# A change to a kernel

A Trainium2 kernel in Tile for eight cores. Each change is traced through the code before it is run; then its result is given, and at the end why.

## The inputs

From the reference program:

~~~python
kernel_name = 'mk_adaln_d1_jaxref_r8_c0a7a7'
~~~

The reference program's inputs, by name, type and shape, before any split over the cores:

~~~text
L0_attn_qkv: bfloat16 [4, 512, 256]
L0_attn_in_proj: bfloat16 [768, 256]
L0_attn_in_proj_bias: bfloat16 [768]
L0_attn_out_w: bfloat16 [256, 256]
L0_attn_out_b: bfloat16 [256]
L0_attn_alibi_slopes: bfloat16 [16]
L0_ffn_gate_w: bfloat16 [8, 256]
L0_ffn_w1: bfloat16 [704, 256]
L0_ffn_w3: bfloat16 [704, 256]
L0_ffn_w2: bfloat16 [256, 704]
L0_ffn_a1: bfloat16 [8, 16, 256]
L0_ffn_b1: bfloat16 [8, 704, 16]
L0_ffn_a3: bfloat16 [8, 16, 256]
L0_ffn_b3: bfloat16 [8, 704, 16]
L0_ffn_a2: bfloat16 [8, 16, 704]
L0_ffn_b2: bfloat16 [8, 256, 16]
L0_c: bfloat16 [4, 256]
L0_wmod: bfloat16 [256, 1536]
~~~

## The kernel

This version passes the check below.

~~~python
import ml_dtypes
import numpy as np
from concourse import bass, mybir
F = mybir.dt.float32
B = mybir.dt.bfloat16
U = mybir.dt.uint32
ALU = mybir.AluOpType
AF = mybir.ActivationFunctionType
NEG = -1.0e30
NWARM = 13
W1, W2, W4, W5, W6 = 2, 2, 2, 15, 8
def input_shard_spec():
    return {
        "L0_attn_qkv": (("core_a", "core_b"), None, None),
        "L0_c": (("core_a", "core_b"), None),
    }
def _bf(a):
    return np.ascontiguousarray(a).astype(ml_dtypes.bfloat16)
def _tables():
    i = np.arange(128)
    kq = np.zeros((2, 36, 768), np.float32)
    aug = np.zeros((36, 2, 16, 32), np.float32)
    order = ((0, 1, 3, 2), (1, 0, 2, 3))
    for h in range(2):
        kq[h, 0, :] = 1.0
        for s in range(4):
            kq[h, 32, s * 128 : s * 128 + 128] = 128 * order[h][s]
            kq[h, 33, s * 128 : s * 128 + 128] = i
            if s % 2 == 0:
                q0 = 512 + s * 64
                kq[h, 32, q0 : q0 + 128] = 128 * order[h][s]
                kq[h, 33, q0 : q0 + 128] = i
        kq[h, 34, 512:640] = 1.0
        kq[h, 35, 512:768] = 1.0
        if h == 0:
            kq[h, 34, 128:256] = NEG
        else:
            kq[h, 35, 384:512] = NEG
    aug[32, 0, :, 18] = -1.0
    aug[33, 0, :, 19] = -1.0
    aug[32, 1, :, 16] = 1.0
    aug[33, 1, :, 17] = 1.0
    aug[34, :, :, 20] = 1.0
    aug[35, :, :, 21] = 1.0
    eidx = np.broadcast_to((np.arange(128) // 16).astype(np.float32)[None, :], (128, 128))
    ones_eo = np.zeros((128, 2, 32), np.float32)
    ones_eo[:, 0, :16] = 1.0
    ones_eo[:, 1, 16:] = 1.0
    sel = np.zeros((128, 2, 128), np.float32)
    hi = np.float32(_bf(np.float32(1e-10)))
    for p in range(2):
        sel[16 * p :: 32, p, :] = hi
        sel[16 * p + 1 :: 32, p, :] = np.float32(1e-10) - hi
    tab = np.concatenate([eidx, ones_eo.reshape(128, 64), sel.reshape(128, 256)], axis=1)
    return _bf(kq), _bf(aug.reshape(36, 1024)), _bf(tab)
def kernel(tc, ins, outs):
    with tc.sbuf_pool(name="sb", bufs=1) as sb, tc.sbuf_pool(name="wk", bufs=2) as wk, tc.psum_pool(
        name="ps", bufs=1
    ) as ps:
        with tc.manual_schedule():
            _body(tc, ins, outs, sb, wk, ps)
def _body(tc, ins, outs, sb, wk, ps):
    nc = tc.nc
    out = outs[0]
    x = ins["L0_attn_qkv"]
    in_proj = ins["L0_attn_in_proj"]
    pbias = ins["L0_attn_in_proj_bias"]
    out_w = ins["L0_attn_out_w"]
    out_b = ins["L0_attn_out_b"]
    slopes = ins["L0_attn_alibi_slopes"]
    gate_w = ins["L0_ffn_gate_w"]
    w1, w3, w2 = ins["L0_ffn_w1"], ins["L0_ffn_w3"], ins["L0_ffn_w2"]
    a1, b1 = ins["L0_ffn_a1"], ins["L0_ffn_b1"]
    a3, b3 = ins["L0_ffn_a3"], ins["L0_ffn_b3"]
    a2, b2 = ins["L0_ffn_a2"], ins["L0_ffn_b2"]
    cin, wmod = ins["L0_c"], ins["L0_wmod"]
    kq_np, aug_np, tab_np = _tables()
    kq_d = nc.inline_tensor(kq_np, name="kq_tab")
    aug_d = nc.inline_tensor(aug_np, name="aug_tab")
    tab_d = nc.inline_tensor(tab_np, name="misc_tab")
    PE, ACT, DVE, POOL = nc.tensor, nc.scalar, nc.vector, nc.gpsimd
    nm = [0]
    def b2t(shape, dt=F):
        nm[0] += 1
        return ps.tile(shape, dt, name=f"pb{nm[0]}", tag="b2", bufs=3)
    def b1t(shape, dt=F):
        nm[0] += 1
        return ps.tile(shape, dt, name=f"pa{nm[0]}", tag="b1", bufs=2)
    def T(shape, name, dt=B):
        return sb.tile(shape, dt, name=name)
    def mm(o, lhsT, rhs, start, stop):
        PE.matmul(o, lhsT=lhsT, rhs=rhs, start=start, stop=stop, skip_group_check=True)
    xt = T([128, 4, 256], "xt")
    kq = T([128, 768], "kq")
    augt = T([128, 2, 16, 32], "augt")
    ipn = T([128, 6, 256], "ipn")
    wvT = T([128, 2, 256], "wvT")
    wp = T([128, 2, 2, 16, 32], "wp")
    vp = T([128, 4, 8, 96], "vp")
    zero = T([128, 512], "zero")
    epsc = T([128, 1], "epsc", F)
    ident = T([128, 128], "ident")
    identf = T([128, 128], "identf", F)
    caus = T([128, 128], "caus")
    DVE.memset(zero[:], 0.0)
    DVE.memset(epsc[:], 1e-5)
    DVE.memset(wp[:], 0.0)
    DVE.memset(vp[:], 0.0)
    hh = nc.sync.partition_id() % 2
    xv = x[0].rearrange("(a i) d -> a i d", i=128)
    for s, tix in enumerate((hh, 1 - hh, 3 - hh, 2 + hh)):
        nc.sync.dma_start(out=xt[:, s], in_=xv[bass.ds(tix, 1)][0])
    ACT.dma_start(out=ipn[:], in_=in_proj.rearrange("(b p) d -> p b d", p=128))
    c_col = T([128, 2], "c_col")
    ACT.dma_start(out=c_col[:], in_=cin[0].rearrange("(k p) -> p k", p=128))
    wm = T([128, 2, 1536], "wm")
    wmv = wmod.rearrange("(k p) n -> p k n", p=128)
    ACT.preload_act_table_set("natural_log_exp_and_others")
    ACT.dma_start(out=wm[:, :, 0:512], in_=wmv[:, :, 0:512])
    POOL.affine_select(
        out=ident[:], in_=zero[:, 0:128], compare_op=ALU.not_equal, fill=1.0, base=0,
        pattern=[[-1, 128]], channel_multiplier=1,
    )
    POOL.memset(augt[:], 0.0)
    POOL.memset(kq[:], 0.0)
    POOL.dma_start(out=augt[0:36].rearrange("p a b c -> p (a b c)"), in_=aug_d[:, :])
    prow = T([1, 768], "prow")
    srow = T([1, 16], "srow")
    orow = T([1, 256], "orow")
    POOL.dma_start(out=prow[:], in_=pbias[None, :])
    POOL.dma_start(out=srow[:], in_=slopes[None, :])
    vb = T([128, 256], "vb")
    POOL.dma_start(out=vb[:], in_=pbias[None, 512:768].to_broadcast([128, 256]))
    nc.sync.dma_start(out=kq[0:36, :], in_=kq_d[bass.ds(hh, 1)][0])
    POOL.affine_select(
        out=caus[:], in_=zero[:, 0:128], compare_op=ALU.is_ge, fill=NEG, base=0,
        pattern=[[1, 128]], channel_multiplier=-1,
    )
    tab = T([128, 448], "tab")
    nc.sync.dma_start(out=tab[:], in_=tab_d[:, :])
    nc.sync.dma_start(out=wm[:, :, 512:1536], in_=wmv[:, :, 512:1536])
    bn_ = {}
    for nme, bt in (("b1", b1), ("b3", b3)):
        bn_[nme] = T([64, 8, 11, 16], nme + "n")
        nc.sync.dma_start(out=bn_[nme][:], in_=bt.rearrange("e (p c) r -> p e c r", c=11))
    b2n = T([64, 8, 4, 16], "b2n")
    nc.sync.dma_start(out=b2n[:], in_=b2.rearrange("e (p c) r -> p e c r", c=4))
    gwn = T([8, 256], "gwn")
    nc.sync.dma_start(out=orow[:], in_=out_b[None, :])
    nc.sync.dma_start(out=gwn[:], in_=gate_w[:, :])
    owT = T([128, 2, 256], "owT")
    w1T = T([128, 2, 704], "w1T")
    w3T = T([128, 2, 704], "w3T")
    a1T = T([128, 2, 128], "a1T")
    a3T = T([128, 2, 128], "a3T")
    w2T = T([128, 6, 256], "w2T")
    a2T = T([128, 6, 128], "a2T")
    FS = [min(f * 128, 576) for f in range(6)]
    for c in range(2):
        nc.sync.dma_start(out=owT[:, c, :], in_=out_w[:, c * 128 : (c + 1) * 128], transpose=True)
    for c in range(2):
        nc.sync.dma_start(out=w1T[:, c, :], in_=w1[:, c * 128 : (c + 1) * 128], transpose=True)
        nc.sync.dma_start(out=w3T[:, c, :], in_=w3[:, c * 128 : (c + 1) * 128], transpose=True)
    for c in range(2):
        for a, aT in ((a1, a1T), (a3, a3T)):
            nc.sync.dma_start(
                out=aT[:, c, :], in_=a.rearrange("e r d -> (e r) d")[:, c * 128 : (c + 1) * 128], transpose=True
            )
    for f, f0 in enumerate(FS):
        nc.sync.dma_start(out=w2T[:, f, :], in_=w2[:, f0 : f0 + 128], transpose=True)
        nc.sync.dma_start(
            out=a2T[:, f, :], in_=a2.rearrange("e r f -> (e r) f")[:, f0 : f0 + 128], transpose=True
        )
    av_ = augt[0:1].rearrange("p s (par a) x -> p s par a x", par=2)
    for s, c0 in ((0, 16), (1, 18)):
        for k in range(2):
            POOL.tensor_scalar(
                av_[:, s, :, :, c0 + k], srow[:].rearrange("p (a par) -> p par a", par=2), 4.0, None, ALU.mult
            )
    for s in range(2):
        POOL.tensor_copy(
            av_[:, s, :, :, 0:16],
            prow[:, s * 256 : s * 256 + 256].rearrange("p (a par d) -> p par a d", par=2, d=16),
        )
    def warm(n, w=512):
        wu = b2t([128, 512])
        for _ in range(n):
            mm(wu[:, 0:w], zero[:, 0:128], zero[:, 0:w], True, True)
    warm(NWARM)
    en = T([128, 2], "en", F)
    rs = T([128, 2], "rs", F)
    sc = T([128, 2], "sc")
    scb = T([128, 2, 128], "scb")
    st = T([128, 4, 6], "st", F)
    mv = T([128, 4, 2], "mv", F)
    lnv = T([128, 4], "lnv", F)
    rstd = T([128, 4], "rstd", F)
    xn = T([128, 4, 256], "xn")
    modc = T([128, 8], "modc", F)
    def mod_cols(dst0, m0):
        p = b1t([128, 4])
        for m in range(2):
            for c in range(2):
                for k in range(2):
                    o = (m0 + m) * 256 + c * 128
                    mm(p[:, m * 2 + c : m * 2 + c + 1], wm[:, k, o : o + 128], sc[:, k : k + 1], k == 0, k == 1)
        DVE.tensor_copy(modc[:, dst0 : dst0 + 2], p[:, 0:2])
        DVE.tensor_scalar(modc[:, dst0 + 2 : dst0 + 4], p[:, 2:4], 1.0, None, ALU.add)
    def stats(k):
        DVE.bn_stats(st[:, k, :], xt[:, k, :])
        DVE.bn_aggr(mv[:, k, :], st[:, k, :])
    def rstds(k0):
        ACT.activation(lnv[:, k0 : k0 + 2], mv[:, k0 : k0 + 2, 1], AF.Ln, bias=epsc[:])
        ACT.activation(rstd[:, k0 : k0 + 2], lnv[:, k0 : k0 + 2], AF.Exp, scale=-0.5)
    def xnorm(k):
        DVE.tensor_scalar(xn[:, k, :], xt[:, k, :], mv[:, k, 0:1], rstd[:, k : k + 1], ALU.subtract, ALU.mult)
    pw = b1t([128, 2, 512], B)
    for c in range(2):
        for b_ in range(4):
            PE.transpose(pw[:, c, b_ * 128 : b_ * 128 + 128], ipn[:, b_, c * 128 : c * 128 + 128], ident[:])
    pv = b1t([128, 2, 256], B)
    for c in range(2):
        for b_ in range(2):
            PE.transpose(pv[:, c, b_ * 128 : b_ * 128 + 128], ipn[:, 4 + b_, c * 128 : c * 128 + 128], ident[:])
    def wpcopy(eng, c, s_):
        eng(
            wp[:, c, s_].rearrange("p (par a) x -> p par a x", par=2)[:, :, :, 0:16],
            pw[:, c, s_ * 256 : s_ * 256 + 256].rearrange("p (a par d) -> p par a d", par=2, d=16),
        )
    ACT.activation(en[:], c_col[:], AF.Exp, scale=-1.0)
    stats(0)
    stats(1)
    rstds(0)
    DVE.tensor_scalar(en[:], en[:], 1.0, None, ALU.add)
    stats(2)
    DVE.reciprocal(rs[:], en[:])
    stats(3)
    rstds(2)
    DVE.tensor_tensor(out=sc[:], in0=rs[:], in1=c_col[:], op=ALU.mult)
    xnorm(0)
    xnorm(1)
    for s_ in (1, 0):
        wpcopy(ACT.copy, 0, s_)
        wpcopy(ACT.copy, 1, s_)
    xnorm(2)
    xnorm(3)
    ACT.copy(wvT[:], pv[:])
    kqT = T([128, 4, 768], "kqT")
    kT, qT = kqT[:, :, 0:512], kqT[:, :, 512:768]
    hT = T([128, 2, 512], "hT")
    hq = hT[:].rearrange("p c (t o i) -> p c t o i", t=2, o=2)
    GO = [0, 1, 2, 3]
    KQ = {}
    def kq_aug(g):
        KQ[g] = b2t([128, 2, 512])
        ws = slice(g * 4, g * 4 + 4)
        mm(KQ[g][:, 0], augt[:, 1, ws, :].rearrange("p a x -> p (a x)"), kq[:, 0:512], True, False)
        mm(KQ[g][:, 1, 0:256], augt[:, 0, ws, :].rearrange("p a x -> p (a x)"), kq[:, 512:768], True, False)
    for g in (0, 2, 1):
        kq_aug(g)
    mod_cols(0, 0)
    pT = [b1t([128, 512], B) for _ in range(2)]
    for k in range(4):
        for c in range(2):
            PE.transpose(pT[c][:, k * 128 : (k + 1) * 128], xn[:, k, c * 128 : (c + 1) * 128], ident[:])
    DVE.tensor_scalar(hT[:, 0, :], pT[0][:], modc[:, 2:3], modc[:, 0:1], ALU.mult, ALU.add)
    ACT.activation(hT[:, 1, :], pT[1][:], AF.Identity, scale=modc[:, 3:4], bias=modc[:, 1:2])
    def kqv(gi, g):
        ws = slice(g * 4, g * 4 + 4)
        p, p2 = KQ[g][:, 0], KQ[g][:, 1, 0:256]
        for c in range(2):
            mm(p, wp[:, c, 1, ws, :].rearrange("p a x -> p (a x)"), hT[:, c, :], False, c == 1)
        for c in range(2):
            mm(p2, wp[:, c, 0, ws, :].rearrange("p a x -> p (a x)"), hq[:, c, :, 0, :], False, c == 1)
        (ACT.copy if gi % 2 == 0 else DVE.tensor_copy)(
            kqT[:, g, :], KQ[g][:].rearrange("p a x -> p (a x)")[:, 0:768]
        )
    def vproj(t):
        p3 = b1t([128, 256])
        for c in range(2):
            mm(p3[:], hT[:, c, t * 128 : (t + 1) * 128], wvT[:, c, :], c == 0, c == 1)
        DVE.tensor_tensor(
            out=vp[:, t].rearrange("p a (two y) -> p a two y", y=48)[:, :, :, 0:16],
            in0=p3[:].rearrange("p (a two y) -> p a two y", two=2, y=16),
            in1=vb[:].rearrange("p (a two y) -> p a two y", two=2, y=16), op=ALU.add,
        )
    kqv(0, 0)
    kqv(1, 2)
    kq_aug(3)
    kqv(2, 1)
    kqv(3, 3)
    attT = T([128, 2, 256], "attT")
    hold = {}
    zsb = T([128, 2, 256], "zsb")
    def score(dst, u, e, par, kb, qs, start):
        G, jj = u
        j = 2 * jj + e
        mm(
            dst, kT[32 * j : 32 * j + 32, par * 2 + G, kb * 128 : (kb + 1) * 128],
            qT[32 * j : 32 * j + 32, par * 2 + G, qs], start, False,
        )
    def score_a(u, par):
        if par == 0:
            EA = wk.tile([128, 2, 2, 2, 256], B, name=f"EA{u[0]}{u[1]}", tag="EA", bufs=3)
            EC = wk.tile([128, 2, 2, 2, 128], B, name=f"EC{u[0]}{u[1]}", tag="EC", bufs=3)
            hold[u] = [EA, EC]
        A = b2t([128, 2, 2, 256])
        for kb in range(2):
            for e in range(2):
                score(A[:, e, kb, :], u, e, par, kb, slice(0, 256), kb == 0)
        for e in range(2):
            mm(A[:, e, 0, 0:128], ident[:], caus[:], False, True)
        ACT.activation(hold[u][0][:, par], A[:], AF.Exp, scale=0.25)
    def score_c(u):
        C = b2t([128, 2, 2, 2, 128])
        for par in range(2):
            for kb in range(2):
                for e in range(2):
                    score(C[:, e, par, kb, :], u, e, par, 2 + kb, slice(128, 256), par == 0 and kb == 0)
        for e in range(2):
            mm(C[:, e, :, 0, :], ident[:], caus[:].unsqueeze(1).to_broadcast([128, 2, 128]), False, True)
        return C
    def exp_c(u, C):
        ACT.activation(hold[u][1][:], C[:], AF.Exp, scale=0.25)
    def zsum(u):
        G, jj = u
        EA, EC = hold[u]
        for par in range(2):
            for kb in range(4):
                for e in range(2):
                    r = slice(64 * jj + 32 * e, 64 * jj + 32 * e + 32)
                    rhs = EA[:, par, e, kb, :] if kb < 2 else EC[:, e, par, kb - 2, :]
                    mm(
                        ZS[r, G, slice(0, 256) if kb < 2 else slice(128, 256)],
                        tab[:, 128 + 32 * par : 160 + 32 * par], rhs, G == 0 and par == 0 and kb == 0, False,
                    )
                    yield
    def zcopy(u):
        G, jj = u
        r = slice(64 * jj, 64 * jj + 64)
        ACT.copy(zsb[r, G, :], ZS[r, G, :])
    def zbc(u):
        G, jj = u
        p = b2t([128, 2, 2, 256])
        for par in range(2):
            for e in range(2):
                r = slice(64 * jj + 32 * e, 64 * jj + 32 * e + 32)
                mm(p[:, e, par, :], tab[r, 192 + 128 * par : 320 + 128 * par], zsb[r, G, :], par == 0, par == 1)
        cc = wk.tile([128, 2, 2, 256], B, name=f"cc{G}{jj}", tag="cc")
        (ACT.copy if u == U4[3] else DVE.tensor_copy)(cc[:], p[:])
        EA, EC = hold[G, jj]
        XA = wk.tile([128, 2, 2, 2, 256], B, name=f"XA{G}{jj}", tag="XA")
        XC = wk.tile([128, 2, 2, 2, 128], B, name=f"XC{G}{jj}", tag="XC")
        for par in range(2):
            DVE.tensor_tensor(
                out=XA[:, par], in0=EA[:, par], in1=cc[:, :, par, :].unsqueeze(2).to_broadcast([128, 2, 2, 256]),
                op=ALU.max,
            )
            DVE.tensor_tensor(
                out=XC[:, :, par], in0=EC[:, :, par],
                in1=cc[:, :, par, 128:256].unsqueeze(2).to_broadcast([128, 2, 2, 128]), op=ALU.max,
            )
        hold[G, jj] += [XA, XC, cc]
    def avs(u):
        G, jj = u
        EA, EC, XA, XC, cc = hold.pop((G, jj))
        for par in range(2):
            blk = slice(32 * par, 32 * par + 32)
            for kb in range(5):
                for e in range(2):
                    j = 2 * jj + e
                    r = slice(32 * j, 32 * j + 32)
                    if kb == 4:
                        mm(AV[r, G, 0:128], v23[:, G * 4 + j, blk], cc[:, e, par, 0:128], False, par == 1)
                        yield
                        continue
                    rx = XA[:, par, e, kb, :] if kb < 2 else XC[:, e, par, kb - 2, :]
                    mm(
                        AV[r, G, slice(0, 256) if kb < 2 else slice(128, 256)], vp[:, kb, G * 4 + j, blk], rx,
                        G == 0 and par == 0 and kb == 0, False,
                    )
                    yield
    def norm(G):
        lz = wk.tile([128, 256], F, name=f"lz{G}", tag="lz")
        rz = wk.tile([128, 256], F, name=f"rz{G}", tag="rz")
        ACT.activation(lz[:], ZS[:, G, :], AF.Ln)
        ACT.activation(rz[:], lz[:], AF.Exp, scale=-1.0)
        DVE.tensor_tensor(out=attT[:, G, :], in0=AV[:, G, :], in1=rz[:], op=ALU.mult)
    def run(*gens):
        gens = list(gens)
        while gens:
            for g_ in list(gens):
                for _ in range(2):
                    if next(g_, 0) == 0:
                        gens.remove(g_)
                        break
    U4 = [(0, 0), (1, 0), (0, 1), (1, 1)]
    score_a(U4[0], 0)
    score_a(U4[0], 1)
    warm(W1)
    vproj(0)
    vproj(1)
    Cn = score_c(U4[0])
    exp_c(U4[0], Cn)
    warm(W2)
    vproj(2)
    vproj(3)
    bT = {}
    bq = {}
    for nme in ("b1", "b3"):
        bq[nme] = T([64, 11, 8, 16], nme + "q")
        POOL.tensor_copy(bq[nme][:], bn_[nme][:].rearrange("p e c r -> p c e r"))
    b2q = T([64, 4, 8, 16], "b2q")
    POOL.tensor_copy(b2q[:], b2n[:].rearrange("p e c r -> p c e r"))
    v23 = T([128, 8, 96], "v23")
    POOL.tensor_tensor(out=v23[:], in0=vp[:, 2], in1=vp[:, 3], op=ALU.add)
    DVE.tensor_copy(scb[:], sc[:].unsqueeze(2).to_broadcast([128, 2, 128]))
    score_a(U4[1], 0)
    DVE.tensor_copy(identf[:], ident[:])
    gg = T([128, 2, 256], "gg", F)
    gs = T([128, 2, 256], "gs", F)
    p = b1t([128, 2, 256])
    for n, m in ((0, 2), (1, 5)):
        for k in range(2):
            mm(p[:, n], scb[:, k, :], wm[:, k, m * 256 : m * 256 + 256], n == 0 and k == 0, n == 1 and k == 1)
    DVE.tensor_copy(gs[:], p[:])
    mod_cols(4, 3)
    sg = T([128, 2, 256], "sg", F)
    raw = T([128, 2, 256], "raw", F)
    POOL.tensor_scalar(sg[:], gs[:], 0.0, 0.5, ALU.is_ge, ALU.subtract)
    POOL.tensor_tensor(out=raw[:], in0=gs[:], in1=sg[:], op=ALU.mult)
    POOL.tensor_scalar(raw[:], raw[:], 0.125, 4.0, ALU.max, ALU.mult)
    POOL.tensor_tensor(out=gg[:], in0=sg[:], in1=raw[:], op=ALU.mult)
    owg = T([128, 2, 256], "owg")
    org = T([1, 256], "org")
    POOL.tensor_tensor(
        out=owg[:], in0=owT[:], in1=gg[:, 0:1, :].to_broadcast([128, 2, 256]), op=ALU.mult
    )
    POOL.tensor_tensor(out=org[:], in0=orow[:], in1=gg[0:1, 0, :], op=ALU.mult)
    POOL.memset(w2T[0:64, 5, :], 0.0)
    POOL.memset(a2T[0:64, 5, :], 0.0)
    ZS = b1t([128, 2, 256])
    AV = b1t([128, 2, 256])
    for n, u in enumerate(U4):
        nxt = U4[n + 1] if n < 3 else None
        if nxt:
            score_a(nxt, 1)
        if n >= 2:
            run(avs(U4[n - 2]), zsum(u))
        else:
            run(zsum(u))
        if nxt:
            Cn = score_c(nxt)
        zcopy(u)
        if nxt:
            exp_c(nxt, Cn)
        zbc(u)
        if n < 2:
            score_a(U4[n + 2], 0)
        if n == 3:
            run(avs(U4[2]))
            norm(0)
    for nme in ("b1", "b3"):
        bT[nme] = T([128, 704], nme + "T")
        p = b2t([128, 11, 64], B)
        for c in range(11):
            PE.transpose(p[:, c, :], bq[nme][:, c].rearrange("p e r -> p (e r)"), ident[0:64, 0:64])
        ACT.copy(bT[nme][:].rearrange("p (i c) -> p i c", c=11), p[:].rearrange("p c i -> p i c"))
    b2r = T([128, 256], "b2r")
    gT = T([128, 2, 8], "gT", F)
    p = b2t([128, 272], B)
    for c in range(4):
        PE.transpose(p[:, c * 64 : c * 64 + 64], b2q[:, c].rearrange("p e r -> p (e r)"), ident[0:64, 0:64])
    for c in range(2):
        PE.transpose(p[:, 256 + 8 * c : 264 + 8 * c], gwn[:, c * 128 : (c + 1) * 128], ident[0:8, 0:8])
    ACT.copy(
        b2r[:].rearrange("p (i c) -> p i c", c=4), p[:, 0:256].rearrange("p (c i) -> p i c", c=4)
    )
    ACT.copy(gT[:], p[:, 256:272].rearrange("p (c e) -> p c e", c=2))
    w2g = T([128, 6, 256], "w2g")
    b2g = T([128, 256], "b2g")
    POOL.tensor_tensor(out=b2g[:], in0=b2r[:], in1=gg[:, 1, :], op=ALU.mult)
    POOL.tensor_tensor(
        out=w2g[:], in0=w2T[:], in1=gg[:, 1:2, :].to_broadcast([128, 6, 256]), op=ALU.mult
    )
    px = b2t([128, 2, 512])[:, :, 0:256]
    for t in range(2):
        mm(px[:, t], ident[:], xt[:, 2 * t, :], True, False)
        mm(px[:, t], kq[0:1, 0:128], org[:], False, False)
    run(avs(U4[3]))
    for t in range(2):
        mm(px[:, t], attT[:, 0, t * 128 : (t + 1) * 128], owg[:, 0, :], False, False)
    norm(1)
    warm(W4, 256)
    x2 = T([128, 2, 256], "x2", F)
    st2 = T([128, 2, 6], "st2", F)
    mv2 = T([128, 2, 2], "mv2", F)
    lnv2 = T([128, 2], "lnv2", F)
    rstd2 = T([128, 2], "rstd2", F)
    xn2 = T([128, 2, 256], "xn2", F)
    for t in range(2):
        mm(px[:, t], attT[:, 1, t * 128 : (t + 1) * 128], owg[:, 1, :], False, True)
    warm(W5, 256)
    for t in range(2):
        DVE.bn_stats(st2[:, t, :], px[:, t])
        DVE.bn_aggr(mv2[:, t, :], st2[:, t, :])
        ACT.activation(lnv2[:, t : t + 1], mv2[:, t, 1:2], AF.Ln, bias=epsc[:])
        ACT.activation(rstd2[:, t : t + 1], lnv2[:, t : t + 1], AF.Exp, scale=-0.5)
    ACT.preload_act_table(AF.Silu)
    h2f = T([128, 2, 256], "h2f", F)
    h2T = T([128, 2, 256], "h2T")
    hp = [b1t([128, 256]) for _ in range(2)]
    for t in range(2):
        DVE.tensor_scalar(xn2[:, t, :], px[:, t], mv2[:, t, 0:1], rstd2[:, t : t + 1], ALU.subtract, ALU.mult)
        for c in range(2):
            PE.transpose(hp[c][:, t * 128 : (t + 1) * 128], xn2[:, t, c * 128 : (c + 1) * 128], identf[:])
    DVE.tensor_scalar(h2f[:, 0, :], hp[0][:], modc[:, 6:7], modc[:, 4:5], ALU.mult, ALU.add)
    ACT.activation(h2f[:, 1, :], hp[1][:], AF.Identity, scale=modc[:, 7:8], bias=modc[:, 5:6])
    DVE.tensor_copy(h2T[:, 0, :], h2f[:, 0, :])
    ACT.copy(h2T[:, 1, :], h2f[:, 1, :])
    warm(W6, 256)
    ACT.copy(x2[:], px)
    P = {}
    def base(f):
        P[f] = b2t([128, 2, 512])
        for n, wt_ in enumerate((w1T, w3T)):
            for c in range(2):
                mm(
                    P[f][:, n, :], wt_[:, c, FS[f] : FS[f] + 128],
                    h2T[:, c, :].unsqueeze(1).to_broadcast([128, 2, 256]), c == 0, False,
                )
    pg = b1t([128, 2, 8])
    for t in range(2):
        for c in range(2):
            mm(pg[:, t, :], h2f[:, c, t * 128 : (t + 1) * 128], gT[:, c, :], c == 0, c == 1)
    zp = b1t([128, 2, 256])
    for n, aT in enumerate((a1T, a3T)):
        for c in range(2):
            mm(zp[:, n, :], aT[:, c, :], h2T[:, c, :], c == 0, c == 1)
    base(0)
    lg = T([128, 2, 8], "lg", F)
    mx = T([128, 2, 8], "mx", F)
    ix = T([128, 2, 8], "ix", U)
    ixf = T([128, 2, 2], "ixf", F)
    oh = T([128, 2, 2, 128], "oh")
    MT = T([128, 2, 256], "MT")
    dd = T([128, 2], "dd", F)
    th = T([128, 2], "th", F)
    rw = T([128, 2, 2], "rw", F)
    for t in range(2):
        DVE.max(mx[:, t, :], pg[:, t, :])
        DVE.max_index(ix[:, t, :], mx[:, t, :], pg[:, t, :])
    DVE.tensor_copy(ixf[:], ix[:, :, 0:2])
    pm = b1t([128, 2, 2, 128], B)
    for s in range(2):
        for t in range(2):
            DVE.tensor_scalar(oh[:, s, t, :], tab[:, 0:128], ixf[:, t, s : s + 1], 2.0, ALU.is_equal, ALU.mult)
            PE.transpose(pm[:, s, t, :], oh[:, s, t, :], ident[:])
    DVE.tensor_copy(MT[:], pm[:].rearrange("p s t i -> p s (t i)"))
    base(1)
    base(2)
    zm = T([128, 2, 2, 256], "zm")
    for n in range(2):
        DVE.tensor_tensor(
            out=zm[:, n], in0=zp[:, n, :].unsqueeze(1).to_broadcast([128, 2, 256]), in1=MT[:], op=ALU.mult
        )
    DVE.tensor_tensor(out=dd[:], in0=mx[:, :, 1], in1=mx[:, :, 0], op=ALU.subtract)
    ACT.activation(th[:], dd[:], AF.Tanh, scale=0.5)
    DVE.tensor_scalar(rw[:, 1, :], th[:], 0.5, 0.5, ALU.mult, ALU.add)
    DVE.tensor_scalar(rw[:, 0, :], th[:], -0.5, 0.5, ALU.mult, ALU.add)
    act = T([128, 6, 512], "act")
    z2p = b1t([128, 512])
    def fin(f):
        p = P.pop(f)
        for n, nme in enumerate(("b1", "b3")):
            mm(p[:, n, :], bT[nme][:, FS[f] : FS[f] + 128], zm[:, n].rearrange("p s t -> p (s t)"), False, True)
        sl = wk.tile([128, 512], B, name=f"sl{f}", tag="sl")
        ACT.activation(sl[:], p[:, 0, :], AF.Silu)
        DVE.tensor_tensor(out=act[:, f, :], in0=p[:, 1, :], in1=sl[:], op=ALU.mult)
    def low(f):
        mm(z2p[:], a2T[:, f, :], act[:, f, :], f == 0, f == 5)
    for step in ("F0", "F1", "B3", "F2", "B4", "L0", "F3", "B5", "L1", "F4", "L2", "F5", "L3", "L4", "L5"):
        {"F": fin, "B": base, "L": low}[step[0]](int(step[1]))
    z2 = T([128, 512], "z2")
    DVE.tensor_tensor(out=z2[:], in0=z2p[:], in1=MT[:].rearrange("p s t -> p (s t)"), op=ALU.mult)
    ob = [T([128, 256], f"ob{t}") for t in range(2)]
    every = [T([128, 8, 256], f"every{t}") for t in range(2)]
    with tc.collective(replica_groups=[list(range(8))], shared_outs=[e_[:] for e_ in every], sems=2) as cc_:
        for t in range(2):
            prev = x2[:, t, :]
            for s_ in range(2):
                y = b1t([128, 256])
                v = slice(s_ * 256 + t * 128, s_ * 256 + t * 128 + 128)
                for f in range(6):
                    mm(y[:], act[:, f, v], w2g[:, f, :], f == 0, False)
                mm(y[:], z2[:, v], b2g[:], False, True)
                dst = wk.tile([128, 256], F, name=f"t1{t}", tag="t1") if s_ == 0 else ob[t]
                DVE.scalar_tensor_tensor(
                    out=dst[:], in0=y[:], scalar=rw[:, s_, t : t + 1], in1=prev, op0=ALU.mult, op1=ALU.add
                )
                prev = dst[:]
            cc_.remote_dma_broadcast_einops(every[t][:], ob[t][:], remote_sem=cc_.sems[t], repeat="R p f -> S p R f")
        for t in range(2):
            cc_.wait_inc(cc_.sems[t], 16, acquire=[every[t][:]])
            for b in range(4):
                (nc.sync if b % 2 == 0 else nc.scalar).dma_start(
                    out=out[b].rearrange("(a i) d -> i a d", i=128)[:, t * 2 : t * 2 + 2, :],
                    in_=every[t][:, 2 * b : 2 * b + 2, :] if t == 0 else every[t][:, 2 * b : 2 * b + 2, :][:, ::-1, :],
                )
~~~

## The check

Each version is built for the chip and then run in the instruction-level simulator with its race detector on. The run must end, and the outputs must be finite and agree with the reference within bounds. A version can fail by a data race, a semaphore race, a deadlock, NaN or inf, wrong values, a read of memory that it has not written, or a refusal by the build. The simulator fills memory that was never written with NaN and refuses most reads of bytes that still belong to an earlier tile. Tile gives a tile its slot at its first write; tiles of one tag take their slots in the order in which the code first writes them, while other ready work may be reordered; a deadlock over slots is found when the kernel is built.

## Change 1, to the kernel above

~~~diff
--- before.py
+++ after.py
@@ -7,6 +7,11 @@
 ALU = mybir.AluOpType
 AF = mybir.ActivationFunctionType
 NEG = -1.0e30
+NEG2 = -1.0e18
+SAFE = 240.0
+AX = mybir.AxisListType
+ET = mybir.EngineType
+I = mybir.dt.int32
 NWARM = 13
 W1, W2, W4, W5, W6 = 2, 2, 2, 15, 8
 def input_shard_spec():
@@ -33,9 +38,9 @@
         kq[h, 34, 512:640] = 1.0
         kq[h, 35, 512:768] = 1.0
         if h == 0:
-            kq[h, 34, 128:256] = NEG
+            kq[h, 34, 128:256] = NEG2
         else:
-            kq[h, 35, 384:512] = NEG
+            kq[h, 35, 384:512] = NEG2
     aug[32, 0, :, 18] = -1.0
     aug[33, 0, :, 19] = -1.0
     aug[32, 1, :, 16] = 1.0
@@ -51,7 +56,10 @@
     for p in range(2):
         sel[16 * p :: 32, p, :] = hi
         sel[16 * p + 1 :: 32, p, :] = np.float32(1e-10) - hi
-    tab = np.concatenate([eidx, ones_eo.reshape(128, 64), sel.reshape(128, 256)], axis=1)
+    hsel = np.zeros((128, 4), np.float32)
+    for j in range(4):
+        hsel[32 * j : 32 * j + 16, j] = 1.0
+    tab = np.concatenate([eidx, ones_eo.reshape(128, 64), sel.reshape(128, 256), hsel], axis=1)
     return _bf(kq), _bf(aug.reshape(36, 1024)), _bf(tab)
 def kernel(tc, ins, outs):
     with tc.sbuf_pool(name="sb", bufs=1) as sb, tc.sbuf_pool(name="wk", bufs=2) as wk, tc.psum_pool(
@@ -80,7 +88,16 @@
     tab_d = nc.inline_tensor(tab_np, name="misc_tab")
     PE, ACT, DVE, POOL = nc.tensor, nc.scalar, nc.vector, nc.gpsimd
     nm = [0]
+    slow = {}
     def b2t(shape, dt=F):
+        if slow:
+            slow["n"] = slow["n"] + 1
+            v = slow["bufs"][slow["n"] % 2][:]
+            if len(shape) == 3:
+                return v.rearrange("p (a b) -> p a b", a=shape[1])
+            if len(shape) == 4:
+                return v.rearrange("p (a b c) -> p a b c", a=shape[1], b=shape[2])
+            return v.rearrange("p (a b c d) -> p a b c d", a=shape[1], b=shape[2], c=shape[3])
         nm[0] += 1
         return ps.tile(shape, dt, name=f"pb{nm[0]}", tag="b2", bufs=3)
     def b1t(shape, dt=F):
@@ -136,7 +153,7 @@
         out=caus[:], in_=zero[:, 0:128], compare_op=ALU.is_ge, fill=NEG, base=0,
         pattern=[[1, 128]], channel_multiplier=-1,
     )
-    tab = T([128, 448], "tab")
+    tab = T([128, 452], "tab")
     nc.sync.dma_start(out=tab[:], in_=tab_d[:, :])
     nc.sync.dma_start(out=wm[:, :, 512:1536], in_=wmv[:, :, 512:1536])
     bn_ = {}
@@ -291,6 +308,7 @@
     kqv(3, 3)
     attT = T([128, 2, 256], "attT")
     hold = {}
+    uid = [0]
     zsb = T([128, 2, 256], "zsb")
     def score(dst, u, e, par, kb, qs, start):
         G, jj = u
@@ -301,8 +319,9 @@
         )
     def score_a(u, par):
         if par == 0:
-            EA = wk.tile([128, 2, 2, 2, 256], B, name=f"EA{u[0]}{u[1]}", tag="EA", bufs=3)
-            EC = wk.tile([128, 2, 2, 2, 128], B, name=f"EC{u[0]}{u[1]}", tag="EC", bufs=3)
+            uid[0] += 1
+            EA = wk.tile([128, 2, 2, 2, 256], B, name=f"EA{uid[0]}", tag="EA", bufs=3)
+            EC = wk.tile([128, 2, 2, 2, 128], B, name=f"EC{uid[0]}", tag="EC", bufs=3)
             hold[u] = [EA, EC]
         A = b2t([128, 2, 2, 256])
         for kb in range(2):
@@ -310,6 +329,12 @@
                 score(A[:, e, kb, :], u, e, par, kb, slice(0, 256), kb == 0)
         for e in range(2):
             mm(A[:, e, 0, 0:128], ident[:], caus[:], False, True)
+        if slow:
+            for e in range(2):
+                i = (par * 2 + u[0]) * 4 + 2 * u[1] + e
+                for kb in range(2):
+                    for t in range(2):
+                        mm(A[:, e, kb, t * 128 : t * 128 + 128], slow["ones"][:], slow["dg"][:, t, i, :], False, True)
         ACT.activation(hold[u][0][:, par], A[:], AF.Exp, scale=0.25)
     def score_c(u):
         C = b2t([128, 2, 2, 2, 128])
@@ -319,6 +344,12 @@
                     score(C[:, e, par, kb, :], u, e, par, 2 + kb, slice(128, 256), par == 0 and kb == 0)
         for e in range(2):
             mm(C[:, e, :, 0, :], ident[:], caus[:].unsqueeze(1).to_broadcast([128, 2, 128]), False, True)
+        if slow:
+            for e in range(2):
+                for par in range(2):
+                    i = (par * 2 + u[0]) * 4 + 2 * u[1] + e
+                    for kb in range(2):
+                        mm(C[:, e, par, kb, :], slow["ones"][:], slow["dg"][:, 1, i, :], False, True)
         return C
     def exp_c(u, C):
         ACT.activation(hold[u][1][:], C[:], AF.Exp, scale=0.25)
@@ -341,16 +372,17 @@
         ACT.copy(zsb[r, G, :], ZS[r, G, :])
     def zbc(u):
         G, jj = u
+        uid[0] += 1
         p = b2t([128, 2, 2, 256])
         for par in range(2):
             for e in range(2):
                 r = slice(64 * jj + 32 * e, 64 * jj + 32 * e + 32)
                 mm(p[:, e, par, :], tab[r, 192 + 128 * par : 320 + 128 * par], zsb[r, G, :], par == 0, par == 1)
-        cc = wk.tile([128, 2, 2, 256], B, name=f"cc{G}{jj}", tag="cc")
+        cc = wk.tile([128, 2, 2, 256], B, name=f"cc{uid[0]}", tag="cc")
         (ACT.copy if u == U4[3] else DVE.tensor_copy)(cc[:], p[:])
         EA, EC = hold[G, jj]
-        XA = wk.tile([128, 2, 2, 2, 256], B, name=f"XA{G}{jj}", tag="XA")
-        XC = wk.tile([128, 2, 2, 2, 128], B, name=f"XC{G}{jj}", tag="XC")
+        XA = wk.tile([128, 2, 2, 2, 256], B, name=f"XA{uid[0]}", tag="XA")
+        XC = wk.tile([128, 2, 2, 2, 128], B, name=f"XC{uid[0]}", tag="XC")
         for par in range(2):
             DVE.tensor_tensor(
                 out=XA[:, par], in0=EA[:, par], in1=cc[:, :, par, :].unsqueeze(2).to_broadcast([128, 2, 2, 256]),
@@ -381,8 +413,9 @@
                     )
                     yield
     def norm(G):
-        lz = wk.tile([128, 256], F, name=f"lz{G}", tag="lz")
-        rz = wk.tile([128, 256], F, name=f"rz{G}", tag="rz")
+        uid[0] += 1
+        lz = wk.tile([128, 256], F, name=f"lz{uid[0]}", tag="lz")
+        rz = wk.tile([128, 256], F, name=f"rz{uid[0]}", tag="rz")
         ACT.activation(lz[:], ZS[:, G, :], AF.Ln)
         ACT.activation(rz[:], lz[:], AF.Exp, scale=-1.0)
         DVE.tensor_tensor(out=attT[:, G, :], in0=AV[:, G, :], in1=rz[:], op=ALU.mult)
@@ -412,6 +445,9 @@
         POOL.tensor_copy(bq[nme][:], bn_[nme][:].rearrange("p e c r -> p c e r"))
     b2q = T([64, 4, 8, 16], "b2q")
     POOL.tensor_copy(b2q[:], b2n[:].rearrange("p e c r -> p c e r"))
+    sq = T([128, 4, 768], "sq")
+    for g in GO:
+        POOL.tensor_tensor(out=sq[:, g], in0=kqT[:, g], in1=kqT[:, g], op=ALU.mult)
     v23 = T([128, 8, 96], "v23")
     POOL.tensor_tensor(out=v23[:], in0=vp[:, 2], in1=vp[:, 3], op=ALU.add)
     DVE.tensor_copy(scb[:], sc[:].unsqueeze(2).to_broadcast([128, 2, 128]))
@@ -454,10 +490,23 @@
         zcopy(u)
         if nxt:
             exp_c(nxt, Cn)
+        if n == 2:
+            pb = b2t([128, 6, 4, 4])
+            for k in range(6):
+                for g in range(4):
+                    mm(pb[:, k, g, :], sq[:, g, k * 128 : k * 128 + 128], tab[:, 448:452], True, True)
         zbc(u)
+        if n == 2:
+            bm = T([128, 2], "bm", F)
+            DVE.tensor_reduce(out=bm[:, 0:1], in_=pb[:].rearrange("p a b c -> p (a b c)"), axis=AX.X, op=ALU.max)
         if n < 2:
             score_a(U4[n + 2], 0)
         if n == 3:
+            pb1 = b2t([1, 128])
+            PE.transpose(pb1[:], bm[:, 0:1], identf[:])
+            safe = T([1, 1], "safe", I)
+            DVE.tensor_reduce(out=bm[0:1, 1:2], in_=pb1[:], axis=AX.X, op=ALU.max)
+            DVE.tensor_scalar(safe[:], bm[0:1, 1:2], SAFE, None, ALU.is_le)
             run(avs(U4[2]))
             norm(0)
     for nme in ("b1", "b3"):
@@ -487,10 +536,45 @@
     for t in range(2):
         mm(px[:, t], ident[:], xt[:, 2 * t, :], True, False)
         mm(px[:, t], kq[0:1, 0:128], org[:], False, False)
+    ok = nc.values_load(safe[:], engines=(ET.PE, ET.Activation, ET.DVE, ET.Pool), min_val=0, max_val=1)
     run(avs(U4[3]))
+    norm(1)
+    with tc.If(ok == 0):
+        mxs = T([128, 2, 16], "mxs", F)
+        dg = T([128, 2, 16, 128], "dg")
+        ones = T([128, 128], "ones")
+        POOL.memset(ones[:], 1.0)
+        bufs2 = [b2t([128, 1024]) for _ in range(2)]
+        slow.update(ones=ones, dg=dg, bufs=bufs2, n=0)
+        for g in range(4):
+            for j in range(4):
+                Sq = b2t([128, 2, 512])
+                r = slice(32 * j, 32 * j + 32)
+                for t in range(2):
+                    nk = 256 * (t + 1)
+                    mm(Sq[:, t, 0:nk], qT[r, g, t * 128 : t * 128 + 128], kT[r, g, 0:nk], True, False)
+                for t in range(2):
+                    mm(Sq[:, t, t * 256 : t * 256 + 128], caus[:], ident[:], False, True)
+                for t in range(2):
+                    i = g * 4 + j
+                    DVE.tensor_reduce(
+                        out=mxs[:, t, i : i + 1], in_=Sq[:, t, 0 : 256 * (t + 1)], axis=AX.X, op=ALU.max
+                    )
+                    DVE.tensor_scalar(dg[:, t, i, :], ident[:], mxs[:, t, i : i + 1], -1.0, ALU.mult, ALU.mult)
+        for u in U4:
+            score_a(u, 0)
+            score_a(u, 1)
+            Cn = score_c(u)
+            exp_c(u, Cn)
+            run(zsum(u))
+            zcopy(u)
+            zbc(u)
+            run(avs(u))
+        norm(0)
+        norm(1)
+    slow.clear()
     for t in range(2):
         mm(px[:, t], attT[:, 0, t * 128 : (t + 1) * 128], owg[:, 0, :], False, False)
-    norm(1)
     warm(W4, 256)
     x2 = T([128, 2, 256], "x2", F)
     st2 = T([128, 2, 6], "st2", F)
~~~

### Trace

1. The hunks, in order.
- Constants `NEG2`, `SAFE`, `AX`, `ET`, `I`.
- The mask rows 34 and 35 of `kq` change from -1e30 to -1e18.
- `tab` gains 4 columns `hsel`, giving [128, 452].
- `b2t` gains a branch that hands out views of two fixed PSUM tiles while `slow` is filled.
- `score_a` and `score_c` gain extra matmuls under `slow`; names now come from `uid`.
- `sq` [128,4,768] is made on POOL.
- At n == 2 come `pb` (tag b2) and `bm`; at n == 3 come `pb1` (tag b2) and `safe`.
- `norm(1)` moves up. A register load and a `tc.If(ok == 0)` block redo attention with `mxs`, `dg`, `ones` and two b2 tiles.

2. Can -1e18 fail to mask? The score product holds -1e18 and `exp` is taken at scale 0.25, so the argument is -2.5e17 and the result is 0. The reason for the smaller constant shows in `sq`: kqT rows carrying the mask square to 1e36, which bf16 holds. With -1e30 the square would be inf, and inf times a zero of `hsel` would be NaN. Closed by `NEG2 = -1.0e18`.

3. `tab`: 128 + 64 + 256 = 448, plus 4 is 452, matching `T([128, 452], "tab")`. The old slices end at 192 + 256 = 448, so none moves. `tab[:, 448:452]` is `hsel`, with ones on rows 32j to 32j+15, which are the data rows of head j; rows 16 to 21 (the alibi and mask rows) get 0.

4. `sq` reads all 768 columns of each `kqT[:, g]`. These are written in full by `kqv` from `KQ[g]...[:, 0:768]`, and the unused rows are real zeros because `wp` and `augt` are memset. POOL touches only SBUF here. SBUF growth is 6144 (`sq`) + 8192 (`dg`) + 256 + 128 and a few small tiles, near 15 KiB, on a base of roughly 160 KiB against about 208 KiB. Space closes.

5. `pb` is 6·4·4 = 96 fp32, 384 bytes in one bank. Trip k=0,g=0 writes columns 0:4 with start True; k=3,g=1 writes 52:56; the last writes 92:96. Does each start damage the previous result? The Trainium skill's PSUM page states that `first_mm` clears bits over the bank and not data, and nothing here accumulates later. All 96 columns are written before the `tensor_reduce`. Closed.

6. Slots of tag b2 at n = 2: score tile A, C, `pb`, then the `p` of `zbc`, with three slots. `pb` is freed by a DVE reduce issued after `zbc`'s DVE work. Does `p` need `pb`'s slot? A is freed by an ACT exp issued before `exp_c`, so `p` can take A's slot. At n = 3 the next `p` takes C's slot, freed by `exp_c`, and `pb1` can take the slot of the `p` of n = 2, whose copy to `cc` stands earlier on DVE. No cycle.

7. `pb1`: the transpose of `bm[:, 0:1]` [128,1] gives [1,128], fp32 in and fp32 out, with `identf` written at n = 0's prelude. Only column 0 of `bm` is read, and all its 128 rows are written. The second reduce writes `bm[0:1, 1:2]`, then `safe` takes 0 or 1 as int32, which suits `min_val=0, max_val=1`. Each same-engine dependency is through a tracked tile.

8. `norm(1)` moved: it reads ZS and AV after `run(avs(U4[3]))`, as needed, and writes `attT[:, 1]`, read only after the If. The following px matmuls with `attT[:, 0]` still come after `norm(0)`.

9. Slots at the If. `px` is live until `ACT.copy(x2[:], px)`. `bufs2` is built before `slow.update`, so both are real b2 tiles: 1 + 2 = 3 slots. Does a fourth get requested inside? `Sq`, `A`, `C` and `p` all pass `if slow:` and return views. Shapes: length 3 [128,2,512], length 4 [128,2,2,256], length 5 [128,2,2,2,128]; each is 1024 elements, equal to the tile. The earlier transposes' tiles are released by ACT copies issued before. After `slow.clear()`, `warm(W4, 256)` asks for a tile and gets a slot from `bufs2`. No overcommitment.

10. Slow branch arithmetic. For g=0, j=0: `Sq[:, 0, 0:256]` and `Sq[:, 1, 0:512]` each start in their own bank. `caus` as lhsT against `ident` gives its transpose, [query, key], at key block 0 for t=0 and block 2 for t=1, the same blocks that `score_a` (kb 0, queries 0:128) and `score_c` (block 2) mask. The reduce reads only columns 0:256(t+1), all written. The last trip g=3, j=3 uses i = 15. In `score_a`, i = (par·2+G)·4 + 2jj + e is the same numbering. `ones` against the diagonal adds -max per query, a constant over keys, so its bf16 rounding cancels in the softmax.

11. Row tiles in one bank: in `Sq`, a 32-row matmul and then a 128-row one write the same bank, while successive j alternate between two buffers. Is that the row-tile collision? The skill's PSUM page names different row tiles of one tiling mode. Each j's banks are disjoint from the next j's, and reuse at j+2 waits on the DVE reads of the same tile. Closed for j against j+1.

12. ZS and AV in the branch: u = (0,0) starts with G == 0, par == 0, kb == 0 on rows 0:64, clearing bits there. (1,0) has no start and finds its columns' bits clear, so it overwrites and then accumulates. (0,1) and (1,1) do the same on rows 64:128. Stale first-pass sums are therefore dropped. `hold` was emptied by `hold.pop` and is refilled by `score_a`. EA, XA and cc rotate with one u live at a time. `hp` takes the b1 slots only after the branch's `norm` calls.

13. Control flow. `values_load` names PE, Activation, DVE and Pool. The block issues matmuls, ACT, DVE and one `POOL.memset`, and no DMA, so the absent SP has no work in it. How the builder treats an If whose value lives on four engines inside `manual_schedule` is not printed, and the Trainium skill does not say.

14. Weighing. No printed line writes late, overlaps or overflows. The riskiest new access is the pair of reused PSUM tiles beside the open `px`; it is closed by `bufs2` being allocated before `slow.update` and by three slots sufficing. The fast path is unchanged apart from a harmless mask constant and side computations, and the slow path computes the same softmax. The remaining risk is a build refusal or a hang around the If. The forecast is a pass.

Verdict before the run: it passes the check (chance of passing: 73 in 100).

### Result

The version passed the check.

## Why change 1 passed

A near version deadlocked:

~~~text
concourse.bass_interp.DeadlockException: Deadlock detected!
Tile pb43_817 (needed by I-812, BassTileConditionalBlock from kernel.py::534) is waiting for a slot of tag 'b2' of pool 'ps' (bufs=3); only 1 of that tag's slots is held (by pb42_769), but this control-flow block can't start until as many are free as its body uses.
If the tiles on a line above must be live at the same time, raise bufs= for their tag or give some of them another tag.
Core 0, ins I-1387, InstMatmult from kernel.py::100 deadlocked waiting for instruction I-1381, InstTensorTensor from kernel.py::413 to complete in instruction I-1387
[cut]
~~~

From that version to this one:

~~~diff
--- before.py
+++ after.py
@@ -89,5 +89,14 @@
     PE, ACT, DVE, POOL = nc.tensor, nc.scalar, nc.vector, nc.gpsimd
     nm = [0]
+    slow = {}
     def b2t(shape, dt=F):
+        if slow:
+            slow["n"] = slow["n"] + 1
+            v = slow["bufs"][slow["n"] % 2][:]
+            if len(shape) == 3:
+                return v.rearrange("p (a b) -> p a b", a=shape[1])
+            if len(shape) == 4:
+                return v.rearrange("p (a b c) -> p a b c", a=shape[1], b=shape[2])
+            return v.rearrange("p (a b c d) -> p a b c d", a=shape[1], b=shape[2], c=shape[3])
         nm[0] += 1
         return ps.tile(shape, dt, name=f"pb{nm[0]}", tag="b2", bufs=3)
@@ -301,5 +310,4 @@
     hold = {}
     uid = [0]
-    slow = {}
     zsb = T([128, 2, 256], "zsb")
     def score(dst, u, e, par, kb, qs, start):
@@ -537,4 +545,6 @@
         ones = T([128, 128], "ones")
         POOL.memset(ones[:], 1.0)
+        bufs2 = [b2t([128, 1024]) for _ in range(2)]
+        slow.update(ones=ones, dg=dg, bufs=bufs2, n=0)
         for g in range(4):
             for j in range(4):
@@ -552,5 +562,4 @@
                     )
                     DVE.tensor_scalar(dg[:, t, i, :], ident[:], mxs[:, t, i : i + 1], -1.0, ALU.mult, ALU.mult)
-        slow.update(ones=ones, dg=dg)
         for u in U4:
             score_a(u, 0)
@@ -564,4 +573,5 @@
         norm(0)
         norm(1)
+    slow.clear()
     for t in range(2):
         mm(px[:, t], attT[:, 0, t * 128 : (t + 1) * 128], owg[:, 0, :], False, False)
~~~

The weak place is the PSUM tag `b2`, which has `bufs=3`. One slot is held across the `tc.If(ok == 0)` block by the tile behind `px`, opened before the block, written after it by the `attT` matmuls and then read, last by `ACT.copy(x2[:], px)`. Two slots are left for the body.

The near version had no branch in `b2t`, so each `Sq`, `A`, `C` and `p` in the body was a tile of its own. It deadlocked with `only 1 of that tag's slots is held (by pb42_769), but this control-flow block can't start until as many are free as its body uses`. The rule comes from that message: the block's slots must be free before it starts. The held tile is the one behind `px`: `b2t` and `b1t` share the counter `nm`, and `px` is the 42nd tile that they make, hence `pb42`. With it live, the body can have at most two; the message does not print the count wanted, but more than two follows from one held slot of three.

`bufs2 = [b2t([128, 1024]) for _ in range(2)]` takes exactly two while `slow` is still empty. `slow.update(ones=ones, dg=dg, bufs=bufs2, n=0)` then turns later requests into views of them, so 1 + 2 = 3. `slow.clear()` gives `warm(W4, 256)` and the later code real tiles again.

The run shows the build and the simulator accepting this; which arm ran is not printed.

On a chip. No chip run of this version is shown, and a pass in the simulator leaves that open.

The trace in hindsight. The forecast was right. Step 9 decided it: `px` plus `bufs2` is three slots, and every later request in the body returns a view. It counted slots without naming the rule that the block waits for its whole demand at its start.

Step 11 is true in what it closes, since each `Sq` view fills two banks and successive j alternate between the two buffers. It leaves one pair open: within one `Sq`, a 32-row matmul at `32 * j` and the 128-row `caus` matmul share a bank, and the step never closes that pair.

Step 13 left the builder's handling of the If open; the pass settles that it builds. Step 5's 96 columns and step 9's 1024 elements recount correctly. Step 4's base of "roughly 160 KiB" was an estimate.

To carry over. When a Tile control-flow block takes PSUM tiles of a tag that is also held across the block by a tile that its body does not use, as the one behind `px` here, add the slots held outside to all those its body takes, and compare the sum with `bufs`, since the block cannot start until its whole share is free.
